# A change to a kernel

A Trainium2 kernel in raw Bass for eight cores. Each change is traced through the code before it is run; then its result is given, and at the end why.

## The inputs

From the reference program:

~~~python
kernel_name = 'mk_conv_preact_d2_conv_nhwc256_b5a441'
_drawn_inputs = setup_inputs
def setup_inputs(seed: int = 0):
    np.random.seed(seed)
    _w = jnp.asarray
    def _rec_inputs():
        import jax
        import jax.numpy as jnp
        _gk = jax.random.key(seed)
        x = -8.268e-05 + 0.9999 * jax.random.normal(jax.random.fold_in(_gk, 1), (16, 112, 112, 256), jnp.float32)
        return x
    x = _rec_inputs()
    def _L0_conv_setup():
        import jax, jax.numpy as jnp
        import numpy as np
        @jax.custom_vjp
        def ste_sign(x):
            return jnp.where(x >= 0, jnp.ones((), x.dtype), -jnp.ones((), x.dtype))
        def _ste_fwd(x):
            return (ste_sign(x), x)
        def _ste_bwd(x, g):
            return (g * (jnp.abs(x) <= 1).astype(g.dtype),)
        ste_sign.defvjp(_ste_fwd, _ste_bwd)
        key = jax.random.key(seed)
        k1, k2 = jax.random.split(key)
        x = jax.random.normal(k1, (16, 112, 112, 256), dtype=jnp.float32)
        kernel = jax.random.normal(k2, (3, 3, 256, 1), dtype=jnp.float32) * 0.1
        return {'x': x, 'kernel': kernel}
    _L0_conv_all = _L0_conv_setup()
    _L0_conv_in = {k: v for k, v in _L0_conv_all.items() if k in ('kernel', )}
    del _L0_conv_all
    def _L1_conv_setup():
        import jax, jax.numpy as jnp
        import numpy as np
        @jax.custom_vjp
        def ste_sign(x):
            return jnp.where(x >= 0, jnp.ones((), x.dtype), -jnp.ones((), x.dtype))
        def _ste_fwd(x):
            return (ste_sign(x), x)
        def _ste_bwd(x, g):
            return (g * (jnp.abs(x) <= 1).astype(g.dtype),)
        ste_sign.defvjp(_ste_fwd, _ste_bwd)
        key = jax.random.key(seed)
        k1, k2 = jax.random.split(key)
        x = jax.random.normal(k1, (16, 112, 112, 256), dtype=jnp.float32)
        kernel = jax.random.normal(k2, (3, 3, 256, 1), dtype=jnp.float32) * 0.1
        return {'x': x, 'kernel': kernel}
    _L1_conv_all = _L1_conv_setup()
    _L1_conv_in = {k: v for k, v in _L1_conv_all.items() if k in ('kernel', )}
    del _L1_conv_all
    return {
        "x": x,
        "L0_conv_kernel": _L0_conv_in["kernel"],
        "L1_conv_kernel": _L1_conv_in["kernel"],
    }
def setup_inputs(seed=0):
    import zlib
    import numpy as np
    out = dict(_drawn_inputs(seed))
    spreads = {}
    factors = {}
    for name, (base, spread) in spreads.items():
        noise = np.random.default_rng([zlib.crc32(name.encode()), seed]).standard_normal(out[name].shape)
        drawn = base * np.exp(spread * noise) if base else spread * noise
        out[name] = jnp.asarray(drawn.astype(out[name].dtype))
    for name, factor in factors.items():
        out[name] = (out[name] * factor).astype(out[name].dtype)
    return out
~~~

## The kernel

This version passes the check below. Lines that stand in the diff are not repeated here, as marked.

~~~python
from contextlib import ExitStack
import numpy as np
import concourse.bass as bass
from concourse import mybir
from concourse.bass_utils import run_bass_kernel_spmd
ALU = mybir.AluOpType
ACT = mybir.ActivationFunctionType
F32 = mybir.dt.float32
BF16 = mybir.dt.bfloat16
FP8 = mybir.dt.float8e4
U32 = mybir.dt.uint32
BYTE = mybir.dt.uint8
NCORES = 8
N, H, W, C = 16, 112, 112, 256
GROUP = 8
# ... lines 16 to 42 stand in the diff
MEANS0_AT = MEAN1_AT + PAIR
# ... lines 44 to 98 stand in the diff
        image_sum_ready = sem("image_sum_ready")
        conv_sum_ready = sem("conv_sum_ready")
        own_mean0_ready = sem("own_mean0_ready")
# ... lines 102 to 118 stand in the diff
            j = i % PAIR
            return slots[0:H, i // PAIR % SLOTS, :, j * W:(j + 1) * W]
        def means1_and_carried(p):
            return slots[0:H, p % SLOTS, 0, MEAN1_AT:MEANS0_AT + PAIR]
        def means1(p):
# ... lines 124 to 193 stand in the diff
                        sp.wait_ge(added, HALVES * p + half + 1)
                        store(p, channels_of(half))
# ... lines 196 to 233 stand in the diff
                                     accum_out=image_sum(i)).then_inc(image_sum_ready, 1)
            def sum_conv(i):
                p = i // PAIR
                act.wait_ge(conv0_ready, p + 1)
                if p >= SUMS:
                    act.wait_ge(totals_ready, p - SUMS + 1)
                if i >= RING:
                    act.wait_ge(conv_sum_ready, i - RING + 1)
# ... lines 242 to 263 stand in the diff
            for p in range(PAIRS):
                for j in range(PAIR):
                    sum_conv(p * PAIR + j)
                end = min(summed + 2 * PAIR, (p + 1 + LEAD) * PAIR, ITEMS)
                for i in range(summed, end):
# ... lines 269 to 291 stand in the diff
            dve.wait_ge(tap_sums_ready, 2)
# ... lines 293 to 327 stand in the diff
                channels = channels_of(half)
                for i in range(p * PAIR, (p + 1) * PAIR):
                    nc.vector.scalar_tensor_tensor(sign_of(1, i, channels), slot_of(i)[:, channels, :], mean1_of(i),
                                                   item(i)[:, channels, :], ALU.add, ALU.is_le).then_inc(sign1_ready, 1)
            def add(p, half):
                dve.wait_ge(conv1_ready, HALVES * p + half + 1)
                channels = channels_of(half)
                where = pair(p)[:, :, channels, :]
                taken = slots[0:H, p % SLOTS, channels, 0:PAIR * W].rearrange("h c (j w) -> h j c w", j=PAIR)
                nc.vector.tensor_tensor(where, where, taken, ALU.subtract).then_inc(added, 1)
            for i in range(SLOTS * PAIR):
                sign0(i)
            for p in range(PAIRS):
                take_means(p)
# ... lines 342 to 352 stand in the diff
                for _ in range(count):
                    nc.tensor.matmul(slots[:, SLOTS - 1, GROUP - 1, 0:M], idle[:, :], idle[:, :], start=True, stop=True,
# ... lines 355 to 363 stand in the diff
                    where, what = means1_and_carried(p), pair_sums[:, p % SUMS, :]
                else:
# ... lines 366 to 397 stand in the diff
            pe.wait_ge(constants_set, CONSTANTS)
            bring_own_mean0(0)
# ... lines 400 to 430 stand in the diff
~~~

## The check

Each version is built for the chip and then run in the instruction-level simulator with its race detector on. The run must end, and the outputs must be finite and agree with the reference within bounds. A version can fail by a data race, a semaphore race, a deadlock, NaN or inf, wrong values, a read of memory that it has not written, or a refusal by the build. The simulator fills memory that was never written with NaN and refuses most reads of bytes that still belong to an earlier tile. The race detector takes semaphore waits and drains, with what follows from them, as order. Queue order serves between TensorE's matmuls and transposes, except in the row-tile case below; on another engine it does not order a compute instruction's write after an earlier compute instruction's read, whatever the distance. It also counts as data races, when nothing orders them, two engines on one PSUM bank and 32-partition quadrant, reads included; two matmuls from different row tiles of one tiling mode into one bank and quadrant; and two Pool instructions in which different Q7 cores both read or both write the same 16 partitions, the cores being counted from each operand's start partition. A wait on an engine's compute instruction covers its earlier compute instructions. Most reads of SBUF or PSUM bytes last written under another tensor's name are refused, padding included.

## Change 1, to the kernel above

~~~diff
--- before.py
+++ after.py
@@ -16,27 +16,24 @@
 CC = C // NCORES
 GROUPS = CC // GROUP
 ITEMS = GROUPS * N
-BLOCK = 4
-BLOCKS = ITEMS // BLOCK
 LAYERS = 2
 TAPS = 3
 M = 128
 PITCH = H + 1
 BAND_ROW = TAPS * PITCH
-CHANNEL_BANDS = LAYERS * BAND_ROW
-GAP = M - PITCH + 1
-FIRST_BANDS = GROUP * CHANNEL_BANDS
-OTHERS_AT = FIRST_BANDS + GAP
-BANDS = CC * CHANNEL_BANDS + GAP
-BAND_W = BANDS + GAP
-ROW_W = M + BANDS + M
-BAND_ROWS = CC * LAYERS
-FIRST_ROWS = GROUP * LAYERS
+GROUP_ROWS = GROUP * LAYERS
+GROUP_BANDS = GROUP_ROWS * BAND_ROW
+REGION = GROUP_BANDS + M - PITCH + 1
+ROW_W = M + REGION
+BAND_RING = 2
 COPIES = 28
-BUFFERS = 7
 PAIR = 2
 PAIRS = ITEMS // PAIR
-BLOCK_PAIRS = BLOCK // PAIR
+GROUP_PAIRS = N // PAIR
+BUFFERS = 15
+FETCHED = 8
+SINGLE_PAIRS = 3
+SINGLE = SINGLE_PAIRS * PAIR
 SLOTS = 2
 SLOT_PITCH = 256
 MEAN1_AT = PAIR * W
@@ -44,55 +41,57 @@
 HALVES = 2
 HALF = GROUP // HALVES
 BANK_CHANNELS = 512 // SLOT_PITCH
-SINGLE_BLOCKS = 3
-SINGLE = SINGLE_BLOCKS * BLOCK
 LEAD = 4
-BEFORE_ROWS = 2
-BEFORE_BANDS = 4
-BEFORE_OTHERS = 8
-WARM_UP = (40, 14, 4)
+PLACE_PAIR, STORE_ROWS_PAIR, LOAD_BANDS_PAIR = 0, 1, 3
+WARM_UP = (50, 14, 4)
 RING = 2
 SUMS = 8
 HALVED = 1
-CONSTANTS = 7
+CONSTANTS = 9
+FIRST_FILLS = 2
 DMA = 16
+STEEP = 2.0 ** 120
+def twice(half_word):
+    return float(np.array([half_word << 16 | half_word], np.uint32).view(np.float32)[0])
 def sign_conv_kernel(nc, x, k, out):
-    band_rows = nc.dram_tensor("band_rows", [COPIES, ROW_W], BYTE, kind="Internal").ap()
+    band_rows = nc.dram_tensor("band_rows", [COPIES, GROUPS, ROW_W], BYTE, kind="Internal").ap()
     with ExitStack() as ctx:
         def sb(name, shape, dt):
             return ctx.enter_context(nc.sbuf_tensor(name, shape, dt))
         def sem(name):
             return ctx.enter_context(nc.semaphore(name))
-        blocks = sb("blocks", [H, BUFFERS, BLOCK, GROUP, W], F32)
-        bands = sb("bands", [H + 1, BAND_W], FP8)
+        pairs = sb("pairs", [H, BUFFERS, PAIR, GROUP, W], F32)
+        bands = sb("bands", [H + 1, BAND_RING, REGION], FP8)
         signs = [sb(f"signs{layer}", [H + 1, RING, GROUP, PAIR, W + 2], BF16) for layer in range(LAYERS)]
         unread = [sb(f"unread{layer}", [H, RING, GROUP, W], BF16) for layer in range(LAYERS)]
         pair_sums = sb("pair_sums", [H, SUMS, 2 * PAIR], F32)
         means = sb("means", [H, SLOTS, 2 * PAIR], F32)
+        minus_means0 = sb("minus_means0", [H, SLOTS, PAIR], F32)
         conv_sums = sb("conv_sums", [H, SUMS, PAIR], F32)
         compared = sb("compared", [H, GROUP, W], BF16)
+        steep = sb("steep", [H, GROUP, W], BF16)
         averager = sb("averager", [H, H], F32)
         idle = sb("idle", [H, M], BF16)
-        taps = sb("taps", [BAND_ROWS, TAPS, TAPS], F32)
-        tap_rows = sb("tap_rows", [BAND_ROWS, BAND_ROW + 1], FP8)
-        zeros = sb("zeros", [COPIES, M], FP8)
-        tap_sums = sb("tap_sums", [BAND_ROWS, 3, TAPS], F32)
-        sum_rows = sb("sum_rows", [BAND_ROWS, BAND_ROW + 1], FP8)
+        probe = sb("probe", [H, 1], BF16)
+        row_taps = sb("row_taps", [COPIES, GROUPS, GROUP_ROWS, TAPS, TAPS], F32)
+        rows = sb("rows", [COPIES, ROW_W], FP8)
+        taps = sb("taps", [GROUPS * GROUP_ROWS, TAPS, TAPS], F32)
+        tap_sums = sb("tap_sums", [GROUPS * GROUP_ROWS, 3, TAPS], F32)
+        sum_rows = sb("sum_rows", [GROUPS * GROUP_ROWS, BAND_ROW + 1], FP8)
         slots = ctx.enter_context(nc.psum_tensor("slots", [M, SLOTS, GROUP, SLOT_PITCH], F32))
+        idle_set = sem("idle_set")
+        rows_cleared = sem("rows_cleared")
+        constants_set = sem("constants_set")
+        first_ones_set = sem("first_ones_set")
+        row_taps_loaded = sem("row_taps_loaded")
+        row_taps_signed = sem("row_taps_signed")
+        taps_placed = sem("taps_placed")
         taps_loaded = sem("taps_loaded")
-        idle_set = sem("idle_set")
-        zeros_set = sem("zeros_set")
         taps_signed = sem("taps_signed")
-        taps_placed = sem("taps_placed")
         tap_sums_ready = sem("tap_sums_ready")
         sum_rows_ready = sem("sum_rows_ready")
-        first_rows_stored = sem("first_rows_stored")
-        other_rows_stored = sem("other_rows_stored")
-        first_bands = sem("first_bands")
-        other_bands = sem("other_bands")
-        first_sums = sem("first_sums")
-        other_sums = sem("other_sums")
-        constants_set = sem("constants_set")
+        rows_stored = sem("rows_stored")
+        bands_loaded = [sem(f"bands_loaded{g}") for g in range(GROUPS)]
         first_loaded = [sem(f"first_loaded{i}") for i in range(SINGLE)]
         loaded = [sem(f"loaded{b}") for b in range(BUFFERS)]
         stored = [sem(f"stored{b}") for b in range(BUFFERS)]
@@ -102,17 +101,19 @@
         totals_ready = sem("totals_ready")
         means_ready = sem("means_ready")
         means_taken = sem("means_taken")
+        minus_means_ready = sem("minus_means_ready")
         compared_ready = sem("compared_ready")
+        steep_ready = sem("steep_ready")
+        first_sign0_ready = sem("first_sign0_ready")
         sign0_ready = sem("sign0_ready")
         conv0_ready = sem("conv0_ready")
         sign1_ready = sem("sign1_ready")
         conv1_ready = sem("conv1_ready")
         added = sem("added")
         def pair(p):
-            b, q = divmod(p, BLOCK_PAIRS)
-            return blocks[:, b % BUFFERS, q * PAIR:(q + 1) * PAIR, :, :]
+            return pairs[:, p % BUFFERS, :, :, :]
         def item(i):
-            return pair(i // PAIR)[:, i % PAIR, :, :]
+            return pairs[:, i // PAIR % BUFFERS, i % PAIR, :, :]
         def channels_of(half):
             return slice(half * HALF, (half + 1) * HALF)
         def slot_of(i):
@@ -124,70 +125,61 @@
             return slots[0:H, p % SLOTS, 0, MEAN1_AT:MEANS0_AT]
         def mean1_of(i):
             return means[:, i // PAIR % SLOTS, i % PAIR:i % PAIR + 1]
-        def mean0_of(i):
-            if i < SLOTS * PAIR:
-                return slots[0:H, i // PAIR, i % PAIR * BANK_CHANNELS, MEANS0_AT:MEANS0_AT + 1]
-            return means[:, i // PAIR % SLOTS, PAIR + i % PAIR:PAIR + i % PAIR + 1]
+        def own_mean0(i):
+            return slots[0:H, i // PAIR, i % PAIR * BANK_CHANNELS, MEANS0_AT:MEANS0_AT + 1]
+        def minus_mean0(i):
+            return minus_means0[:, i // PAIR % SLOTS, i % PAIR:i % PAIR + 1]
         def image_sums(p):
             return pair_sums[:, (p - SLOTS) % SUMS, PAIR:2 * PAIR]
         def image_sum(i):
             return image_sums(i // PAIR)[:, i % PAIR:i % PAIR + 1]
-        def by_scalar(i):
-            return SLOTS * PAIR <= i < ITEMS and i % PAIR == 1
-        def scalar_signs(i):
-            return sum(map(by_scalar, range(i)))
         def sign_of(layer, i, channels):
             return signs[layer][0:H, i // PAIR % RING, channels, i % PAIR, 1:W + 1]
         def halved(p):
             return p >= PAIRS - HALVED
-        def store_rows(queue, first, end, at, signal):
-            queue.dma_start(
-                band_rows[:, M + at:M + at + (end - first) * BAND_ROW].rearrange("r (c t) -> c r t", c=end - first),
-                tap_rows[first:end, 0:BAND_ROW].bitcast(BYTE).unsqueeze(1).broadcast_to([end - first, COPIES, BAND_ROW])
-            ).then_inc(signal, DMA)
-        def store_zeros(queue, at, count, signal):
-            queue.dma_start(band_rows[:, at:at + count], zeros[:, 0:count].bitcast(BYTE)).then_inc(signal, DMA)
-        def load_bands(queue, first, end, signal):
-            for h in range(0, H, COPIES):
-                src = bass.AP(band_rows.tensor, M + 1 - h + first, [[ROW_W - 1, COPIES], [1, end - first]])
-                queue.dma_start(bands[h:h + COPIES, first:end].bitcast(BYTE), src).then_inc(signal, DMA)
-        def load_sums(queue, first, end, at, signal):
-            end_at = at + (end - first) * BAND_ROW
-            queue.dma_start(bands[H:H + 1, at:end_at].bitcast(BYTE).rearrange("p (c t) -> p c t", c=end - first),
-                            sum_rows[first:end, 0:BAND_ROW].bitcast(BYTE)).then_inc(signal, DMA)
-            queue.dma_start(bands[H:H + 1, end_at:end_at + GAP].bitcast(BYTE), zeros[0:1, 0:GAP].bitcast(BYTE)
-                            ).then_inc(signal, DMA)
+        def place_taps(g):
+            row = rows[:, M:M + GROUP_BANDS].rearrange("r (c d t) -> r c d t", d=TAPS, t=PITCH)
+            for dy in range(TAPS):
+                nc.vector.tensor_scalar(row[:, :, :, TAPS - 1 - dy], row_taps[:, g, :, dy, :],
+                                        -4.0, None, ALU.mult, saturate=False).then_inc(taps_placed, 1)
+        def load_bands(queue, g, parts):
+            for h in range(parts.start * COPIES, parts.stop * COPIES, COPIES):
+                src = bass.AP(band_rows.tensor, g * ROW_W + M + 1 - h, [[GROUPS * ROW_W - 1, COPIES], [1, REGION - 1]])
+                queue.dma_start(bands[h:h + COPIES, g % BAND_RING, 0:REGION - 1].bitcast(BYTE), src
+                                ).then_inc(bands_loaded[g], DMA)
+        def load_sums(queue, g):
+            queue.dma_start(bands[H:H + 1, g % BAND_RING, 0:GROUP_BANDS].bitcast(BYTE).rearrange("p (c t) -> p c t", c=GROUP_ROWS),
+                            sum_rows[g * GROUP_ROWS:(g + 1) * GROUP_ROWS, 0:BAND_ROW].bitcast(BYTE)
+                            ).then_inc(bands_loaded[g], DMA)
         block = ctx.enter_context(nc.Block())
         @block.sync
         def _(sp):
-            def load(b):
-                if b >= BUFFERS:
-                    sp.wait_ge(stored[b % BUFFERS], b // BUFFERS * BLOCK_PAIRS * DMA)
-                sp.dma_start(blocks[:, b % BUFFERS, :, :, :], x[b]).then_inc(loaded[b % BUFFERS], DMA)
-            def load_first(i):
-                sp.dma_start(item(i), x[i // BLOCK, :, i % BLOCK, :, :]).then_inc(first_loaded[i], DMA)
+            def load_item(i):
+                sp.dma_start(item(i), x[i // PAIR, :, i % PAIR, :, :]).then_inc(first_loaded[i], DMA)
+            def load(p):
+                if p >= BUFFERS:
+                    sp.wait_ge(stored[p % BUFFERS], p // BUFFERS * DMA)
+                sp.dma_start(pair(p), x[p]).then_inc(loaded[p % BUFFERS], DMA)
             def store(p, channels):
-                b, q = divmod(p, BLOCK_PAIRS)
-                sp.dma_start(out[b, :, q * PAIR:(q + 1) * PAIR, channels, :], pair(p)[:, :, channels, :]
-                             ).then_inc(stored[b % BUFFERS], DMA)
-            for i in range(BEFORE_ROWS):
-                load_first(i)
-            sp.wait_ge(first_rows_stored, 3 * DMA)
-            for i in range(BEFORE_ROWS, BEFORE_BANDS):
-                load_first(i)
-            sp.wait_ge(first_bands, H // COPIES * DMA)
-            for i in range(BEFORE_BANDS, BEFORE_OTHERS):
-                load_first(i)
+                sp.dma_start(out[p, :, :, channels, :], pair(p)[:, :, channels, :]).then_inc(stored[p % BUFFERS], DMA)
+            def store_rows(g):
+                sp.wait_ge(taps_placed, TAPS * (g + 1))
+                sp.dma_start(band_rows[:, g, :], rows[:, :].bitcast(BYTE)).then_inc(rows_stored, DMA)
+            sp.dma_start(row_taps[:, :, :, :, :].rearrange("r g c a b -> r (g c a b)"),
+                         bass.AP(k.tensor, 0, [[0, COPIES], [1, GROUPS * GROUP_ROWS * TAPS * TAPS]])
+                         ).then_inc(row_taps_loaded, DMA)
+            load_item(0)
+            store_rows(0)
+            load_item(1)
+            sp.wait_ge(constants_set, CONSTANTS)
+            sp.wait_ge(rows_stored, DMA)
+            load_bands(sp, 0, slice(0, 2))
             sp.wait_ge(sum_rows_ready, 3)
-            load_sums(sp, FIRST_ROWS, BAND_ROWS, OTHERS_AT, other_sums)
-            store_zeros(sp, ROW_W - M, M, other_rows_stored)
-            store_rows(sp, FIRST_ROWS, BAND_ROWS, OTHERS_AT, other_rows_stored)
-            for i in range(BEFORE_OTHERS, SINGLE):
-                load_first(i)
-            sp.wait_ge(other_rows_stored, 2 * DMA)
-            load_bands(sp, OTHERS_AT, BAND_W, other_bands)
-            for b in range(SINGLE_BLOCKS, BUFFERS):
-                load(b)
+            load_sums(sp, 0)
+            for i in range(PAIR, SINGLE):
+                load_item(i)
+            for p in range(SINGLE_PAIRS, FETCHED):
+                load(p)
             for p in range(PAIRS):
                 if halved(p):
                     for half in range(HALVES):
@@ -196,38 +188,69 @@
                 else:
                     sp.wait_ge(added, HALVES * (p + 1))
                     store(p, slice(0, GROUP))
-                b, q = divmod(p, BLOCK_PAIRS)
-                if q == BLOCK_PAIRS - 1 and b >= 1 and b - 1 + BUFFERS < BLOCKS:
-                    load(b - 1 + BUFFERS)
+                if p + FETCHED < PAIRS:
+                    load(p + FETCHED)
+                g = p // GROUP_PAIRS + 1
+                if g < GROUPS and p % GROUP_PAIRS == STORE_ROWS_PAIR:
+                    store_rows(g)
+                if g < GROUPS and p % GROUP_PAIRS == LOAD_BANDS_PAIR:
+                    sp.wait_ge(rows_stored, DMA * (g + 1))
+                    if g >= BAND_RING:
+                        sp.wait_ge(conv1_ready, HALVES * GROUP_PAIRS * (g - 1))
+                    load_bands(sp, g, slice(0, H // COPIES))
+                    load_sums(sp, g)
             for b in range(BUFFERS):
-                sp.wait_ge(stored[b], sum(HALVES if halved(p) else 1 for p in range(PAIRS)
-                                          if p // BLOCK_PAIRS % BUFFERS == b) * DMA)
+                sp.wait_ge(stored[b], sum(HALVES if halved(p) else 1 for p in range(PAIRS) if p % BUFFERS == b) * DMA)
         @block.gpsimd
         def _(pool):
-            nc.gpsimd.memset(signs[0][96:H + 1, :, :, :, :], -1.0).then_inc(constants_set, 1)
-            nc.gpsimd.memset(signs[1][96:H + 1, :, :, :, :], 1.0).then_inc(constants_set, 1)
-            pool.wait_ge(constants_set, 2)
-            for layer, beside in enumerate((-0.5, 0.5)):
-                for edge in (0, W + 1):
-                    nc.gpsimd.memset(signs[layer][0:H, :, :, :, edge:edge + 1], beside).then_inc(constants_set, 1)
-            nc.gpsimd.memset(averager[:, :], 1.0 / (H * W * GROUP)).then_inc(constants_set, 1)
-            for p in range(PAIRS):
+            fills = [(averager[:, :], 1.0 / (H * W * GROUP)),
+                     (bands[96:H + 1, :, GROUP_BANDS:].bitcast(F32), 0.0),
+                     (signs[0][96:H + 1, 1, :, :, :].bitcast(F32), twice(0xBF80))]
+            fills += [(signs[1][96:H + 1, r, :, :, :].bitcast(F32), twice(0x3F80)) for r in range(RING)]
+            fills += [(signs[layer][0:H, :, :, :, edge:edge + 1], beside)
+                      for layer, beside in enumerate((-0.5, 0.5)) for edge in (0, W + 1)]
+            pool.wait_ge(first_ones_set, 1)
+            for count, (where, value) in enumerate(fills):
+                if count == FIRST_FILLS:
+                    pool.wait_ge(taps_placed, TAPS)
+                if count:
+                    pool.wait_ge(constants_set, count)
+                nc.gpsimd.memset(where, value).then_inc(constants_set, 1)
+            def clip0(i):
+                nc.gpsimd.tensor_scalar(sign_of(0, i, slice(0, GROUP)), (compared if i % PAIR else steep)[:, :, :],
+                                        0.0, -1.0, ALU.min, ALU.max).then_inc(sign0_ready, 1)
+            def total(p):
                 pool.wait_ge(conv_sum_ready, PAIR * (p + 1))
                 if p >= SUMS:
                     pool.wait_ge(means_ready, p - SUMS + 1)
                 nc.gpsimd.tensor_tensor(pair_sums[:, p % SUMS, 0:PAIR], image_sums(p), conv_sums[:, p % SUMS, :],
                                         ALU.subtract).then_inc(totals_ready, 1)
+            total(0)
+            for p in range(PAIRS - 1):
+                if p + SLOTS < PAIRS:
+                    even, odd = (p + SLOTS) * PAIR, (p + SLOTS) * PAIR + 1
+                    pool.wait_ge(minus_means_ready, p + 1)
+                    if p:
+                        pool.wait_ge(sign0_ready, PAIR * p)
+                    nc.gpsimd.tensor_scalar(steep[:, :, :], item(even), minus_mean0(even), STEEP,
+                                            ALU.add, ALU.mult).then_inc(steep_ready, 1)
+                    pool.wait_ge(conv0_ready, p + 1)
+                    pool.wait_ge(steep_ready, p + 1)
+                    clip0(even)
+                    pool.wait_ge(compared_ready, p + 1)
+                    clip0(odd)
+                total(p + 1)
         @block.scalar
         def _(act):
             def sum_image(i):
-                b, j = divmod(i, BLOCK)
+                p = i // PAIR
                 if i < SINGLE:
                     act.wait_ge(first_loaded[i], DMA)
-                elif j == 0:
-                    whole = sum(c % BUFFERS == b % BUFFERS for c in range(SINGLE_BLOCKS, b + 1))
-                    act.wait_ge(loaded[b % BUFFERS], whole * DMA)
-                if i // PAIR >= SUMS:
-                    act.wait_ge(totals_ready, i // PAIR - SUMS + 1)
+                elif i % PAIR == 0:
+                    whole = sum(q % BUFFERS == p % BUFFERS for q in range(SINGLE_PAIRS, p + 1))
+                    act.wait_ge(loaded[p % BUFFERS], whole * DMA)
+                if p >= SUMS:
+                    act.wait_ge(totals_ready, p - SUMS + 1)
                 if i >= RING:
                     act.wait_ge(image_sum_ready, i - RING + 1)
                 nc.scalar.activation(unread[0][:, i % RING, :, :], item(i), ACT.Copy,
@@ -242,22 +265,18 @@
                 nc.scalar.activation(unread[1][:, i % RING, :, :], slot_of(i), ACT.Copy,
                                      accum_out=conv_sums[:, p % SUMS, i % PAIR:i % PAIR + 1]).then_inc(conv_sum_ready, 1)
             def compare(i):
-                act.wait_ge(means_taken, i // PAIR - SLOTS + 1)
-                if scalar_signs(i):
-                    act.wait_ge(sign0_ready, max(filter(by_scalar, range(i))) + 1)
-                nc.scalar.activation(compared[:, :, :], item(i), ACT.Sign, bias=mean0_of(i), scale=-1.0
-                                     ).then_inc(compared_ready, 1)
+                p = i // PAIR - SLOTS
+                act.wait_ge(minus_means_ready, p + 1)
+                if p:
+                    act.wait_ge(sign0_ready, PAIR * p)
+                nc.scalar.activation(compared[:, :, :], item(i), ACT.Sign, bias=minus_mean0(i)).then_inc(compared_ready, 1)
             act.dma_start(taps[:, :, :], k.rearrange("c l a b -> (c l) a b")).then_inc(taps_loaded, DMA)
-            act.wait_ge(zeros_set, 2)
-            store_zeros(act, 0, M, first_rows_stored)
-            store_zeros(act, M + FIRST_BANDS, GAP, first_rows_stored)
-            act.wait_ge(taps_placed, TAPS)
-            store_rows(act, 0, FIRST_ROWS, 0, first_rows_stored)
+            act.wait_ge(idle_set, 1)
+            nc.scalar.activation(probe[:, :], idle[:, 0:1], ACT.Sign)
             sum_image(0)
-            act.wait_ge(first_rows_stored, 3 * DMA)
-            load_bands(act, 0, OTHERS_AT - 1, first_bands)
-            act.wait_ge(sum_rows_ready, 3)
-            load_sums(act, 0, FIRST_ROWS, 0, first_sums)
+            act.wait_ge(constants_set, CONSTANTS)
+            act.wait_ge(rows_stored, DMA)
+            load_bands(act, 0, slice(2, 4))
             summed = SLOTS * PAIR
             for i in range(1, summed):
                 sum_image(i)
@@ -269,23 +288,22 @@
                     sum_image(i)
                 summed = end
                 if p + SLOTS < PAIRS:
-                    for i in range((p + SLOTS) * PAIR, (p + SLOTS + 1) * PAIR):
-                        if by_scalar(i):
-                            compare(i)
+                    compare((p + SLOTS) * PAIR + 1)
         @block.vector
         def _(dve):
             nc.vector.memset(idle[:, :].bitcast(U32), 0).then_inc(idle_set, 1)
-            nc.vector.memset(tap_rows[:, :].bitcast(U32), 0).then_inc(zeros_set, 1)
-            nc.vector.memset(zeros[:, :].bitcast(U32), 0).then_inc(zeros_set, 1)
+            nc.vector.memset(rows[:, :].bitcast(U32), 0).then_inc(rows_cleared, 1)
+            nc.vector.memset(signs[0][96:H + 1, 0, :, :, :].bitcast(F32), twice(0xBF80)).then_inc(first_ones_set, 1)
+            dve.wait_ge(row_taps_loaded, DMA)
+            nc.vector.tensor_scalar(row_taps[:, 0, :, :, :], row_taps[:, 0, :, :, :], 0.0, 0.5, ALU.is_ge, ALU.subtract
+                                    ).then_inc(row_taps_signed, 1)
+            dve.wait_ge(rows_cleared, 1)
+            dve.wait_ge(row_taps_signed, 1)
+            place_taps(0)
             dve.wait_ge(taps_loaded, DMA)
             nc.vector.tensor_scalar(taps[:, :, :], taps[:, :, :], 0.0, 0.5,
                                     ALU.is_ge, ALU.subtract).then_inc(taps_signed, 1)
             dve.wait_ge(taps_signed, 1)
-            dve.wait_ge(zeros_set, 2)
-            row = tap_rows[:, 0:BAND_ROW].rearrange("c (d t) -> c d t", d=TAPS)
-            for dy in range(TAPS):
-                nc.vector.tensor_scalar(row[:, :, TAPS - 1 - dy], taps[:, dy, :],
-                                        -4.0, None, ALU.mult, saturate=False).then_inc(taps_placed, 1)
             upper, lower, whole = (tap_sums[:, s, :] for s in range(3))
             nc.vector.tensor_tensor(upper, taps[:, 0, :], taps[:, 1, :], ALU.add).then_inc(tap_sums_ready, 1)
             nc.vector.tensor_tensor(lower, taps[:, 1, :], taps[:, 2, :], ALU.add).then_inc(tap_sums_ready, 1)
@@ -293,35 +311,29 @@
             nc.vector.tensor_tensor(whole, upper, taps[:, 2, :], ALU.add).then_inc(tap_sums_ready, 1)
             dve.wait_ge(tap_sums_ready, 3)
             sums = sum_rows[:, 0:BAND_ROW].rearrange("c (d t) -> c d t", d=TAPS)
-            nc.vector.tensor_scalar(sums, whole.unsqueeze(2).broadcast_to([BAND_ROWS, TAPS, PITCH]),
+            nc.vector.tensor_scalar(sums, whole.unsqueeze(2).broadcast_to([GROUPS * GROUP_ROWS, TAPS, PITCH]),
                                     2.0, None, ALU.mult, saturate=False).then_inc(sum_rows_ready, 1)
             dve.wait_ge(sum_rows_ready, 1)
             nc.vector.tensor_scalar(sums[:, :, 0], lower, 2.0, None, ALU.mult,
                                     saturate=False).then_inc(sum_rows_ready, 1)
             nc.vector.tensor_scalar(sums[:, :, H - 1], upper, 2.0, None, ALU.mult,
                                     saturate=False).then_inc(sum_rows_ready, 1)
+            nc.vector.tensor_scalar(row_taps[:, 1:, :, :, :], row_taps[:, 1:, :, :, :], 0.0, 0.5, ALU.is_ge, ALU.subtract
+                                    ).then_inc(row_taps_signed, 1)
             dve.wait_ge(constants_set, CONSTANTS)
             def sign0(i):
-                p = i // PAIR
-                if p >= RING:
-                    dve.wait_ge(conv0_ready, p - RING + 1)
-                if by_scalar(i):
-                    dve.wait_ge(compared_ready, scalar_signs(i + 1))
-                    nc.vector.tensor_scalar(sign_of(0, i, slice(0, GROUP)), compared[:, :, :], 0.0, 1.0,
-                                            ALU.is_le, ALU.subtract).then_inc(sign0_ready, 1)
-                else:
-                    if p < SLOTS:
-                        dve.wait_ge(own_mean0_ready, i + 1)
-                    else:
-                        dve.wait_ge(means_taken, p - SLOTS + 1)
-                    nc.vector.tensor_scalar(sign_of(0, i, slice(0, GROUP)), item(i), mean0_of(i), 1.0,
-                                            ALU.is_ge, ALU.subtract).then_inc(sign0_ready, 1)
+                dve.wait_ge(own_mean0_ready, i + 1)
+                nc.vector.tensor_scalar(sign_of(0, i, slice(0, GROUP)), item(i), own_mean0(i), 1.0,
+                                        ALU.is_ge, ALU.subtract).then_inc(first_sign0_ready, 1)
             def take_means(p):
                 dve.wait_ge(means_ready, p + 1)
-                taken, brought = means[:, p % SLOTS, :], means1_and_carried(p)
-                if p + SLOTS >= PAIRS:
-                    taken, brought = means[:, p % SLOTS, 0:PAIR], means1(p)
-                nc.vector.tensor_copy(taken, brought).then_inc(means_taken, 1)
+                if p + SLOTS < PAIRS:
+                    carried = means1_and_carried(p)
+                    nc.vector.tensor_copy(means[:, p % SLOTS, :], carried).then_inc(means_taken, 1)
+                    nc.vector.tensor_scalar(minus_means0[:, p % SLOTS, :], carried[:, PAIR:], -1.0, None, ALU.mult
+                                            ).then_inc(minus_means_ready, 1)
+                else:
+                    nc.vector.tensor_copy(means[:, p % SLOTS, 0:PAIR], means1(p)).then_inc(means_taken, 1)
             def bit1(p, half):
                 if p >= RING:
                     dve.wait_ge(conv1_ready, HALVES * (p - RING + 1))
@@ -342,11 +354,13 @@
                 dve.wait_ge(means_taken, p + 1)
                 for half in range(HALVES):
                     bit1(p, half)
-                if p + SLOTS < PAIRS:
-                    for i in range((p + SLOTS) * PAIR, (p + SLOTS + 1) * PAIR):
-                        sign0(i)
                 for half in range(HALVES):
                     add(p, half)
+                g = p // GROUP_PAIRS + 1
+                if g < GROUPS and p % GROUP_PAIRS == PLACE_PAIR:
+                    dve.wait_ge(row_taps_signed, 2)
+                    dve.wait_ge(rows_stored, DMA * g)
+                    place_taps(g)
         @block.tensor
         def _(pe):
             def warm_up(count):
@@ -355,9 +369,9 @@
                                      skip_group_check=True)
             def bring_own_mean0(i):
                 pe.wait_ge(image_sum_ready, i + 1)
-                nc.tensor.matmul(mean0_of(i), averager[:, :], image_sum(i),
+                nc.tensor.matmul(own_mean0(i), averager[:, :], image_sum(i),
                                  start=True, stop=True, skip_group_check=True).then_inc(own_mean0_ready, 1)
-            def means(p):
+            def bring_means(p):
                 pe.wait_ge(totals_ready, p + 1)
                 if p + SLOTS < PAIRS:
                     pe.wait_ge(image_sum_ready, (p + SLOTS + 1) * PAIR)
@@ -366,32 +380,28 @@
                     where, what = means1(p), pair_sums[:, p % SUMS, 0:PAIR]
                 nc.tensor.matmul(where, averager[:, :], what,
                                  start=False, stop=True, skip_group_check=True).then_inc(means_ready, 1)
-            def conv(layer, p):
-                g = p * PAIR // N
-                if layer == 0:
-                    if p == 0:
-                        pe.wait_ge(first_bands, H // COPIES * DMA)
-                        pe.wait_ge(first_sums, 2 * DMA)
-                    elif p * PAIR == N:
-                        pe.wait_ge(other_bands, H // COPIES * DMA)
-                        pe.wait_ge(other_sums, 2 * DMA)
-                    pe.wait_ge(sign0_ready, (p + 1) * PAIR)
-                for half in range(HALVES):
-                    if layer == 1:
-                        pe.wait_ge(sign1_ready, (HALVES * p + half + 1) * PAIR)
-                    elif p >= SLOTS:
-                        pe.wait_ge(added, HALVES * (p - SLOTS) + half + 1)
-                    for c in range(half * HALF, (half + 1) * HALF):
-                        for dx in range(TAPS):
-                            at = (((g * GROUP + c) * LAYERS + layer) * TAPS + dx) * PITCH + (GAP if g else 0)
-                            last = nc.tensor.matmul(
-                                slots[:, p % SLOTS, c, 0:PAIR * W], bands[:, at:at + M],
-                                signs[layer][:, p % RING, c, :, dx:dx + W],
-                                start=(layer == 0 and c % BANK_CHANNELS == 0 and dx == 0),
-                                stop=(layer == 1 and dx == TAPS - 1), skip_group_check=True)
-                    if layer == 1:
-                        last.then_inc(conv1_ready, 1)
-                if layer == 0:
+            def conv(layer, p, half):
+                g = p // GROUP_PAIRS
+                if layer == 1:
+                    pe.wait_ge(sign1_ready, (HALVES * p + half + 1) * PAIR)
+                elif p < SLOTS:
+                    pe.wait_ge(first_sign0_ready, (p + 1) * PAIR)
+                else:
+                    pe.wait_ge(sign0_ready, (p - SLOTS + 1) * PAIR)
+                    pe.wait_ge(added, HALVES * (p - SLOTS) + half + 1)
+                if layer == 0 and p % GROUP_PAIRS == 0 and half == 0:
+                    pe.wait_ge(bands_loaded[g], (H // COPIES + 1) * DMA)
+                for c in range(half * HALF, (half + 1) * HALF):
+                    for dx in range(TAPS):
+                        at = ((c * LAYERS + layer) * TAPS + dx) * PITCH
+                        last = nc.tensor.matmul(
+                            slots[:, p % SLOTS, c, 0:PAIR * W], bands[:, g % BAND_RING, at:at + M],
+                            signs[layer][:, p % RING, c, :, dx:dx + W],
+                            start=(layer == 0 and c % BANK_CHANNELS == 0 and dx == 0),
+                            stop=(layer == 1 and dx == TAPS - 1), skip_group_check=True)
+                if layer == 1:
+                    last.then_inc(conv1_ready, 1)
+                elif half == HALVES - 1:
                     last.then_inc(conv0_ready, 1)
             pe.wait_ge(idle_set, 1)
             warm_up(WARM_UP[0])
@@ -400,31 +410,36 @@
             warm_up(WARM_UP[1])
             bring_own_mean0(1)
             warm_up(WARM_UP[2])
-            conv(0, 0)
+            conv(0, 0, 0)
+            conv(0, 0, 1)
             bring_own_mean0(2)
             bring_own_mean0(3)
-            conv(0, 1)
-            means(0)
+            conv(0, 1, 0)
+            bring_means(0)
+            conv(0, 1, 1)
             for p in range(PAIRS):
-                conv(1, p)
+                conv(1, p, 0)
+                conv(1, p, 1)
+                if p + SLOTS < PAIRS:
+                    conv(0, p + SLOTS, 0)
                 if p + 1 < PAIRS:
-                    means(p + 1)
-                if p + SLOTS < PAIRS:
-                    conv(0, p + SLOTS)
+                    bring_means(p + 1)
+                if p + SLOTS < PAIRS:
+                    conv(0, p + SLOTS, 1)
 def build_program():
     nc = bass.Bass("TRN2", target_bir_lowering=False)
-    x = nc.dram_tensor("x", [BLOCKS, H, BLOCK, GROUP, W], F32, kind="ExternalInput").ap()
+    x = nc.dram_tensor("x", [PAIRS, H, PAIR, GROUP, W], F32, kind="ExternalInput").ap()
     k = nc.dram_tensor("k", [CC, LAYERS, TAPS, TAPS], F32, kind="ExternalInput").ap()
-    out = nc.dram_tensor("out", [BLOCKS, H, BLOCK, GROUP, W], F32, kind="ExternalOutput").ap()
+    out = nc.dram_tensor("out", [PAIRS, H, PAIR, GROUP, W], F32, kind="ExternalOutput").ap()
     sign_conv_kernel(nc, x, k, out)
     return nc
 def kernel(x, L0_conv_kernel, L1_conv_kernel):
-    x = np.asarray(x).reshape(N // BLOCK, BLOCK, H, W, NCORES, GROUPS, GROUP).transpose(4, 5, 0, 2, 1, 6, 3)
-    x = np.ascontiguousarray(x).reshape(NCORES, BLOCKS, H, BLOCK, GROUP, W)
+    x = np.asarray(x).reshape(N // PAIR, PAIR, H, W, NCORES, GROUPS, GROUP).transpose(4, 5, 0, 2, 1, 6, 3)
+    x = np.ascontiguousarray(x).reshape(NCORES, PAIRS, H, PAIR, GROUP, W)
     k = np.stack([np.asarray(a).reshape(TAPS, TAPS, C).transpose(2, 0, 1)
                   for a in (L0_conv_kernel, L1_conv_kernel)], axis=1)
     in_maps = [{"x": x[c], "k": np.ascontiguousarray(k[c * CC:(c + 1) * CC])} for c in range(NCORES)]
     res = run_bass_kernel_spmd(build_program(), in_maps, core_ids=list(range(NCORES)))
     out = np.stack([res.results[c]["out"] for c in range(NCORES)])
-    out = out.reshape(NCORES, GROUPS, N // BLOCK, H, BLOCK, GROUP, W).transpose(2, 4, 3, 6, 0, 1, 5)
+    out = out.reshape(NCORES, GROUPS, N // PAIR, H, PAIR, GROUP, W).transpose(2, 4, 3, 6, 0, 1, 5)
     return np.ascontiguousarray(out).reshape(N, H, W, C)
~~~

### Trace

1. The diff, in order.
- Constants: blocks of 4 become pairs, `BUFFERS = 15`, `FETCHED = 8`, `BAND_RING = 2`, `REGION`, `CONSTANTS = 9`.
- Tensors: `pairs`, a ringed `bands`, `minus_means0`, `steep`, `probe`, `row_taps`, `rows`. Semaphores are renamed or added.
- Helpers: `own_mean0`, `minus_mean0`, `place_taps`, `load_bands`, `load_sums`.
- SP: loads and stores per pair, band rows per group. Pool: nine fills, `steep`, `clip0`, `total`.
- ACT: probe, half of the group 0 bands, `compare` on odd items. DVE: placed rows, negated means, no later `sign0`.
- PE: `conv` per half, `bring_means` between halves. Host: pair layout.

2. Sizes. CC=32, GROUPS=4, ITEMS=64, PAIRS=32, GROUP_PAIRS=8, BAND_ROW=339, GROUP_ROWS=16, GROUP_BANDS=5424, REGION=5440, ROW_W=5568. Per partition `pairs` takes 15·7168=107520 bytes, `bands` 10880, signs 14592, `unread` 7168, `rows` 5568, `row_taps` 2304, `compared` and `steep` 3584. The sum is near 153 KB, well below 208 KiB. PSUM keeps its 16 KiB.

3. Can the diagonal DMA leave its row? For partition h+j the source is column 129-h-j+t of row g in copy j. The lowest is 129-84-27=18 and the highest 129+5438=5567, the last column. The last matmul has `at` = 5311 and reads columns 5311..5438; the DMA writes 0..5438. Partition 112 gets 0..5423 from `load_sums` and the tail from the fill of `bands[96:H + 1, :, GROUP_BANDS:]`. Column 5439 is read by nobody. The leading 128 and trailing 16 bytes of `rows` are zero from the DVE memset. Every band byte read has a writer.

4. Do the taps keep their places? `row[:, :, :, TAPS - 1 - dy]` is [28,16,3] and `row_taps[:, g, :, dy, :]` is [28,16,3]; d is dx and t is 2-dy, as before. The broadcast DMA reads 576 elements, and k holds 32·2·9=576. For an output m≤111 the index m+1-q stays in -110..112, so the neighbouring band's taps at -113..-111 are missed. Values agree.

5. Fills. Their number is 3+2+4=9=CONSTANTS. `twice(0xBF80)` holds two bf16 -1 patterns as a finite fp32, and 114 columns make 57 words. Fills starting at partition 96 and at 0 use different Q7 cores, but each waits `constants_set` ≥ count. `first_ones_set` orders the DVE fill before Pool's edges. Pool waits `taps_placed` ≥ 3, which DVE reaches without Pool, so no cycle starts there.

6. Startup. SP loads `row_taps`, DVE signs and places, SP stores after `taps_placed` 3. Both SP and ACT wait nine constants and `rows_stored` 16 before writing `bands`, so the DMA does not race the tail fill. `bands_loaded[0]` gets two increments from SP, two from ACT and one for the sums: 80, the exact value PE waits on. No partial total is waited for.

7. Later groups. At p=0 DVE waits `row_taps_signed` 2 and `rows_stored` 16, then rewrites `rows`. At p=1 SP waits `taps_placed` 6 and stores; at p=3 it waits 32 and loads region 1. PE needs it for conv(0,8,0) in its iteration 6. For g=2 SP at p=11 waits `conv1_ready` 16, the end of pairs 0..7, before overwriting region 0. For g=3, at p=19, it waits 32, the end of pairs 8..15. The last trip closes too.

8. Buffers. load(15) waits `stored[0]` ≥ 16; load(31) waits `stored[1]` ≥ 32, for stores 1 and 16. Final `stored[1]` is 16+16+32=64, matching the sum. `loaded` counts for p=15 and 16 are one, since pairs 0..2 use `first_loaded`; for p=18 it is two. ACT reaches images of pair p+4 while SP issues load p+8 after pair p, so there is slack.

9. Layer 0 signs. `steep` is (x - mean)·2^120. With |x| near 5 this is below 2^123, so it is finite in bf16; nonzero differences remain beyond magnitude 1. Min 0 and max -1 give 0 for nonnegative and -1 for negative. ACT Sign of x - mean clips the same way, and equality gives 0, matching `is_ge` minus 1. No value changes.

10. Are the scratch buffers safe? Pool rewrites `steep` and ACT rewrites `compared` only after `sign0_ready` ≥ 2p, the clips of trip p-1. `clip0(even)` waits `steep_ready` p+1, the odd one `compared_ready` p+1. The target `signs[0]` slot was last read by conv(0,p), covered by `conv0_ready` p+1.

11. Does DVE overwrite `minus_means0` while Pool or ACT reads trip p-2? take_means(p) waits `means_ready` p+1. bring_means(p) sits in PE trip p-1 behind conv(0,p+1,0), which waited `sign0_ready` 2p. That covers `clip0`, `steep` and `compare` of trip p-1 and earlier. `means` is covered by `sign1_ready` before conv(1,p-1). The item reads on Pool are ordered after the load through `image_sum_ready`, then `means_ready`, then `minus_means_ready`.

12. PSUM. conv(1,p,0) writes the slot's first two banks while DVE reads the last two. conv(0,p+2,0) waits `added` 2p+1, and half 1 waits 2p+2. bring_means(p+1) goes to the other slot after `totals_ready` p+2, so both ACT reads are finished. Its columns 224..227 have clear bits after `start` on channel 0, and it overwrites, as the Trainium skill's PSUM page states for a matmul without `first_mm`. DVE's two reads of `carried` precede `sign1_ready`, which PE waits on.

13. Could the new order lock? bring_means(0) needs totals_ready 1 and six images: conv(0,0,1) releases ACT's sum_conv(0),(1), then images 4..7. The later conv(0,1,1) is not needed. Pool's trip 0 then needs minus_means_ready 1 and compared_ready 1, both available, and conv(0,2,0) gets sign0_ready 2. total(1) precedes bring_means(1) and needs only conv(0,1,1). At the end conv(0,31) waits 60, which 30 trips supply, and total(31) runs in Pool's trip 30.

14. `pair_sums`: image p replaces image p-8 after `totals_ready` p-7. PE's bring_means(p-10) read is earlier, since conv(0,p-8,1) follows bring_means(p-9). Total p waits `means_ready` p-7. Host transposes invert each other with PAIR in place of BLOCK.

15. Forecast: no fault found. The riskiest new access is DVE's rewrite of `minus_means0` beneath Pool and ACT readers; it closes through `pe.wait_ge(sign0_ready, (p - SLOTS + 1) * PAIR)` ahead of `bring_means`. What remains is builder treatment of the new bitcasts and of the four free dims of `row_taps[:, 1:]`, which are contiguous.

Verdict before the run: it passes the check (chance of passing: 86 in 100).

### Result

The version passed the check. It also gave the right result on a Trainium2 chip.

## Why change 1 passed

A near version failed with a data race:

~~~text
RaceCondition: Serialization hazard (Pool instruction with Q7 core 6 writing SBUF partitions 96-111 then Pool instruction with Q7 core 0 writing SBUF partitions 96-111): the earlier instruction is Pool instruction #5 and engine Pool is only synchronized with Pool instructions through #4 when the current instruction issues; two Q7 cores both reading, or both writing, the same 16 SBUF partitions at the same time can corrupt data and hang the Pool engine (seen on trn2 hardware). Make the Pool engine wait for the earlier instruction's completion before it issues the current one.
Earlier instruction:
[cut]
~~~

From that version to this one:

~~~diff
--- before.py
+++ after.py
@@ -48,7 +48,8 @@
 SUMS = 8
 HALVED = 1
-CONSTANTS = 10
+CONSTANTS = 9
+FIRST_FILLS = 2
 DMA = 16
-STEEP = 2.0 ** 127
+STEEP = 2.0 ** 120
 def twice(half_word):
     return float(np.array([half_word << 16 | half_word], np.uint32).view(np.float32)[0])
@@ -82,4 +83,5 @@
         rows_cleared = sem("rows_cleared")
         constants_set = sem("constants_set")
+        first_ones_set = sem("first_ones_set")
         row_taps_loaded = sem("row_taps_loaded")
         row_taps_signed = sem("row_taps_signed")
@@ -202,14 +204,17 @@
         @block.gpsimd
         def _(pool):
-            nc.gpsimd.memset(averager[:, :], 1.0 / (H * W * GROUP)).then_inc(constants_set, 1)
-            nc.gpsimd.memset(bands[96:H + 1, :, GROUP_BANDS:].bitcast(U32), 0).then_inc(constants_set, 1)
-            pool.wait_ge(taps_placed, TAPS)
-            nc.gpsimd.memset(signs[0][96:H + 1, 1, :, :, :].bitcast(F32), twice(0xBF80)).then_inc(constants_set, 1)
-            for r in range(RING):
-                nc.gpsimd.memset(signs[1][96:H + 1, r, :, :, :].bitcast(F32), twice(0x3F80)).then_inc(constants_set, 1)
-            pool.wait_ge(constants_set, 6)
-            for layer, beside in enumerate((-0.5, 0.5)):
-                for edge in (0, W + 1):
-                    nc.gpsimd.memset(signs[layer][0:H, :, :, :, edge:edge + 1], beside).then_inc(constants_set, 1)
+            fills = [(averager[:, :], 1.0 / (H * W * GROUP)),
+                     (bands[96:H + 1, :, GROUP_BANDS:].bitcast(F32), 0.0),
+                     (signs[0][96:H + 1, 1, :, :, :].bitcast(F32), twice(0xBF80))]
+            fills += [(signs[1][96:H + 1, r, :, :, :].bitcast(F32), twice(0x3F80)) for r in range(RING)]
+            fills += [(signs[layer][0:H, :, :, :, edge:edge + 1], beside)
+                      for layer, beside in enumerate((-0.5, 0.5)) for edge in (0, W + 1)]
+            pool.wait_ge(first_ones_set, 1)
+            for count, (where, value) in enumerate(fills):
+                if count == FIRST_FILLS:
+                    pool.wait_ge(taps_placed, TAPS)
+                if count:
+                    pool.wait_ge(constants_set, count)
+                nc.gpsimd.memset(where, value).then_inc(constants_set, 1)
             def clip0(i):
                 nc.gpsimd.tensor_scalar(sign_of(0, i, slice(0, GROUP)), (compared if i % PAIR else steep)[:, :, :],
@@ -289,5 +294,5 @@
             nc.vector.memset(idle[:, :].bitcast(U32), 0).then_inc(idle_set, 1)
             nc.vector.memset(rows[:, :].bitcast(U32), 0).then_inc(rows_cleared, 1)
-            nc.vector.memset(signs[0][96:H + 1, 0, :, :, :].bitcast(F32), twice(0xBF80)).then_inc(constants_set, 1)
+            nc.vector.memset(signs[0][96:H + 1, 0, :, :, :].bitcast(F32), twice(0xBF80)).then_inc(first_ones_set, 1)
             dve.wait_ge(row_taps_loaded, DMA)
             nc.vector.tensor_scalar(row_taps[:, 0, :, :, :], row_taps[:, 0, :, :, :], 0.0, 0.5, ALU.is_ge, ALU.subtract
~~~

The version could most easily have broken in Pool's run of nine fills. Their operands start at partition 96 (`bands[96:H + 1, ...]`, `signs[0][96:H + 1, 1, ...]`, `signs[1][96:H + 1, r, ...]`) and at partition 0 (`averager`, the edge columns). Settled rule: Q7 cores are counted from the operand's start partition, so partitions 96-111 belong to core 0 in a fill that starts at 96 and to core 6 in one that starts at 0. The message adds that Pool must wait for the earlier instruction's completion before issuing the later one.

The line that keeps it right is `pool.wait_ge(constants_set, count)` before every fill but the first. Only Pool's fills raise `constants_set`, so each count means that all earlier fills are complete.

The near version had a single `pool.wait_ge(constants_set, 6)` before the edges. Its first two memsets, `averager` then `bands[96:H + 1, ...]`, had no wait between them. The message says core 6 wrote 96-111 first and core 0 afterwards, with Pool instruction #5 unsynchronized; that order is a start of 0 followed by a start of 96. `averager` is the only Pool fill of the near version that starts at 0 and has a fill starting at 96 after it, so it is the earlier instruction, and the `bands` fill is the first that follows it without a wait. The DVE fill of `signs[0]` is now ordered apart, by `pool.wait_ge(first_ones_set, 1)`.

The trace in hindsight. The forecast was right. Step 5 decided it: it names the differing start partitions, the differing Q7 cores and the wait on `count`. It was brief, and step 15 instead ranked the rewrite of `minus_means0` as the riskiest access; the near run shows that the fills were a real one.

Step 6 says "Both SP and ACT wait nine constants and `rows_stored` 16 before writing `bands`". SP's `load_sums(sp, 0)` also writes `bands`, and both of those waits stand before it on SP, so that holds. Step 12 says "conv(1,p,0) writes the slot's first two banks while DVE reads the last two", which is right for 4 channels at 2 per bank.

The pass settles the builder doubt of step 15 about bitcasts and `row_taps[:, 1:]`.

To carry over. When Pool fills with different start partitions follow one another, map each operand's partitions to Q7 cores from its own start, and check that Pool waits for the earlier fill's completion wherever two cores write the same 16 partitions.
